# A change to a kernel

A Trainium2 kernel in raw Bass. Each change is traced through the code before it is run; then its result is given, and at the end why.

## The inputs

The reference program's inputs, by name, type and shape:

~~~text
x: float32 [128, 128, 64]
adj: float32 [128, 128, 128]
nodemask: float32 [128, 128]
L0_gnn_W1: float32 [128, 192]
L0_gnn_b1: float32 [192]
L0_gnn_W2: float32 [192, 64]
L0_gnn_b2: float32 [64]
L1_gnn_W0: float32 [64, 128]
L1_gnn_b0: float32 [128]
L1_gnn_W1: float32 [128, 128]
L1_gnn_b1: float32 [128]
L1_gnn_W2: float32 [128, 128]
L1_gnn_b2: float32 [128]
L1_gnn_Wout: float32 [128, 64]
L1_gnn_bout: float32 [64]
L2_gnn_weight: float32 [64, 64]
L2_gnn_bias: float32 [64]
L2_gnn_gamma: float32 [64]
L2_gnn_beta: float32 [64]
L3_gnn_t: float32 []
L3_gnn_W1: float32 [128, 64]
L3_gnn_b1: float32 [64]
L3_gnn_W2: float32 [64, 64]
L3_gnn_b2: float32 [64]
L3_gnn_E1: float32 [128, 64]
L3_gnn_be1: float32 [64]
L3_gnn_E2: float32 [64, 1]
L3_gnn_be2: float32 [1]
~~~

## The kernel

This version passes the check below. Parts that the changes do not touch are left out, as marked.

~~~python
import concourse.bass as bass
from concourse import mybir
from contextlib import ExitStack
F32 = mybir.dt.float32
F16 = mybir.dt.float16
I32 = mybir.dt.int32
ALU = mybir.AluOpType
ACT = mybir.ActivationFunctionType
AX = mybir.AxisListType
def gnn_stack_kernel(nc, a, out):
    B, N, F = a["x"].shape
    H = a["L0_gnn_W2"].shape[0]
    D1 = a["L1_gnn_W0"].shape[1]
    GS = 4
    NG = B // GS
# ... lines 16 to 18 left out
    SS = 3
# ... lines 20 to 29 left out
    NXC = B * F // XC
    GX = XC // F
    ctx = ExitStack()
    with ctx:
        def sb(name, shape, dt=F32):
            return ctx.enter_context(nc.sbuf_tensor(name, shape, dt))
        def sem(name):
            return ctx.enter_context(nc.semaphore(name))
        x = sb("x_all", [N, B * F])
        adjT = sb("adjT_all", [N, B * N])
# ... lines 40 to 79 left out
        nm_in = sb("nm_in", [B, N])
        nm = sb("nm", [N, B])
        rcnt = sb("rcnt", [N, 1])
        cnt_col = sb("cnt_col", [N, 1])
        bn6 = sb("bn6", [N, B, 6])
        var = sb("var", [N, B])
        dif = sb("dif", [N, B])
        msum = sb("msum", [N, B])
        std = sb("std", [N, B])
        rstd = sb("rstd", [N, B])
        nmr = sb("nmr", [N, B])
# ... lines 91 to 94 left out
        work = sb("work", [N, 2 * (B * F + 4 * XC)], F16)
        y = work[:, 0:2 * B * F].bitcast(F32)
        tmp = work[:, 2 * B * F:].bitcast(F32).rearrange("p (a c) -> p a c", c=XC)
        places = [0]
        def place(size):
            places[0] += size
            assert places[0] <= 2 * (B * F + 4 * XC)
            return work[:, places[0] - size:places[0]]
        onehot = place(2 * CH)
        onehot2 = place(SS * N)
        rs = place(2 * GS * CH).rearrange("p (u q t j) -> p u q t j", u=2, q=GS, t=SC)
        rs2 = place(2 * GS * SS * N).rearrange("p (u q t j) -> p u q t j", u=2, q=GS, t=SS)
        hostT = place(4 * GS * N).bitcast(F32).rearrange("p (u j) -> p u j", u=2)
        rankT = place(GS * N)
        acc2 = place(4 * SS * H).bitcast(F32).rearrange("p (u c) -> p u c", u=2)
# ... lines 110 to 128 left out
        chunks = sb("chunks", [1, B], I32)
# ... lines 130 to 135 left out
        acc = sb("acc", [N, 4, SU * H])
# ... lines 137 to 139 left out
        SLOT = (1, 3, 4, 6)
# ... lines 141 to 144 left out
        ss = sb("ss", [N, B])
# ... lines 146 to 148 left out
        bank += [ctx.enter_context(nc.psum_tensor(f"bank{n}", [N, 512], F32)) for n in range(4, 8)]
# ... lines 150 to 202 left out
        def layernorm_std(act, n):
            act.wait_ge(s_var64, n)
            nc.scalar.activation(std[:, :], var[:, :], ACT.Sqrt, bias=eps_col[:, 0:1], scale=1.0 / F)\
# ... lines 206 to 224 left out
        with nc.Block() as block:
# ... lines 226 to 269 left out
            def _(pe):
# ... lines 271 to 274 left out
                nc.tensor.matmul(bank[1][:, 0:B], ones[:, :], nm[:, :], start=True, stop=True).then_inc(s_cnt, 1)
            @block.vector
            def _(dve):
                v = nc.vector
                steps = [0]
                def settled(ins):
                    steps[0] += 1
                    ins.then_inc(s_vstep, 1)
                    dve.wait_ge(s_vstep, steps[0])
                v.memset(wmax[:, :], 0.0)
                v.memset(hT0[F:F + 1, :, :], 1.0)
                for m in (l2w, l3w2):
                    v.memset(m[0:F, F:2 * F], 0.0)
                    v.memset(m[F:2 * F, 0:F], 0.0)
                v.memset(l3w1[:, 0:F], 0.0)
                v.memset(l3w1[:, 2 * F:3 * F], 0.0)
                v.memset(wac[F:F + 1, H:2 * H], 0.0)
                def x_stats(n):
                    dve.wait_ge(s_x[n], 16)
                    for b in range(n * B // 4, (n + 1) * B // 4):
                        last = stats(b)
                    last.then_inc(s_bn, 1)
                x_stats(0)
                x_stats(1)
                dve.wait_ge(s_w0, ALL_W0)
                settled(v.tensor_tensor(wac[0:F, 0:H], w1a[:, :], w1b[:, :], ALU.add))
                v.tensor_copy(wac[0:F, H:2 * H], w1b[:, :])
                settled(v.tensor_scalar(wac[:, 0:H], wac[:, 0:H], -1.0, None, ALU.mult))
                v.tensor_reduce(wmax[0:F + 1, :], wac[:, :], AX.X, ALU.max, apply_absolute_value=True)\
                 .then_inc(s_wmax, 1)
                x_stats(2)
                dve.wait_ge(s_nmT, 1)
                v.tensor_copy(nm[:, :], bank[0][:, 0:B]).then_inc(s_nm, 1)
                dve.wait_ge(s_cnt, 1)
                settled(v.tensor_reduce(cnt_col[:, :], bank[1][:, 0:B], AX.X, ALU.add))
                v.reciprocal(rcnt[:, :], cnt_col[:, :])
                dve.wait_ge(s_wall, 1)
                settled(v.tensor_scalar(wmax_all[:, :], wmax_all[:, :], 2.0 ** -60, None, ALU.max))
                settled(v.tensor_scalar(wexp[:, :].bitcast(I32), wmax_all[:, :].bitcast(I32), 0x7F800000, None,
                                        ALU.bitwise_and))
                v.tensor_scalar(unscale[:, :], wexp[:, :], -(2.0 ** -8), None, ALU.mult)
                settled(v.reciprocal(wscale[:, :], wexp[:, :]))
                settled(v.tensor_scalar(wscale[:, :], wscale[:, :], 2.0 ** 8, None, ALU.mult))
                settled(v.tensor_scalar(wac[:, :], wac[:, :], wscale[0:F + 1, :], None, ALU.mult))
                dve.wait_ge(s_const, 1)
                v.tensor_copy(slot_key[:, :], key_i[:, :])
                v.tensor_copy(row16[:, :], row_i[:, :])
                v.tensor_scalar(row_slots[:, :], row_i[0:1, :], -float(SS), None, ALU.mult)
                v.tensor_scalar(cand[:, :], cand_i[:, :], float(SC), None, ALU.mult)
                x_stats(3)
                dve.wait_ge(s_bn, 4)
                layernorm_scales(dve, 1)
        s_adjTp = sem("adj_transposed")
        s_sg = sem("sign_made")
        s_mask = sem("mask_made")
        s_rank = sem("ranks_made")
        s_rs = sem("ranks_copied")
        s_deg = sem("degree_row_copied")
        s_dc = sem("degree_columns_made")
        s_rows = sem("rows_per_candidate_made")
        s_sum = sem("rows_per_candidate_summed")
        s_nop = sem("slot_count_step")
        s_n = sem("slot_counts_ready")
        s_st = sem("first_host_rows_made")
        s_first = sem("first_host_rows_copied")
        s_host = sem("host_rows_ready")
        s_rkT = sem("transposed_ranks_made")
        s_rankT = sem("transposed_ranks_copied")
        s_hr = sem("host_ranks_made")
        s_hostT = sem("host_ranks_copied")
        s_rs2 = sem("host_slot_ranks_made")
        s_h = sem("h_normalised")
        s_hTp = sem("h_transposed")
        s_hT = sem("h_transpose_copied")
        s_AC = sem("AC_product_made")
        s_hi = sem("AC_high_part_made")
        s_lo = sem("AC_low_part_made")
        s_acc0 = sem("sum_initialised")
        s_G = sem("onehot_chunk_made")
        s_D = sem("onehot_difference_made")
        s_G2 = sem("shared_onehot_made")
# ... lines 356 to 362 stand in the diff
        s_hmT = sem("sum_transpose_copied")
        s_W2 = sem("layer0_update_made")
        s_x0 = sem("x_updated_layer0")
        s_bn0 = sem("layer1_stats_made")
        pT, pU, pSmall = bank[6][:, 0:2 * N], bank[7][:, 0:F], bank[7][:, F:F + GS * NC]
        pA3, pDeg, pH, pAC = bank[5], bank[4], bank[4], bank[6]
        def unit(pair, first, count):
            return slots[:, pair * SU * SW:(pair + 1) * SU * SW].rearrange("p (t c) -> p t c", c=SW)[:, first:first + count, 0:H]
        def known(v):
            return isinstance(v, int)
        def pe_adj(pe, g, p, use):
            pe.wait_ge(s_adj[p], use * 16 + 16)
            pe.wait_ge(s_hostT, g)
            for q in range(GS):
                last = nc.tensor.transpose(pA3[:, q * N:(q + 1) * N], adj_in[:, p, q * N:(q + 1) * N], ident[:, :])
            last.then_inc(s_adjTp, 1)
        def pe_h(pe, g):
            for q in range(GS):
                last = nc.tensor.transpose(pH[0:F, q * N:(q + 1) * N], h0[:, q * F:(q + 1) * F], ident[:, :])
            last.then_inc(s_hTp, 1)
        def pe_rank(pe, g, p):
            pe.wait_ge(s_mask, g + 1)
            if known(g) and g == 0:
                pe.wait_ge(s_hT, 1)
            nc.tensor.matmul(pA3[:, :], rankw[:, :], mask[:, p, :], start=True, stop=True)
            nc.tensor.matmul(pDeg[F:F + 1, :], ones16[:, 0:1], mask[:, p, :], start=True, stop=True)\
              .then_inc(s_rank, 1)
        def pe_degrees(pe, g, p):
            pe.wait_ge(s_mask, g + 1)
            pe.wait_ge(s_host, g)
            for q in range(GS):
                last = nc.tensor.matmul(pSmall[:, q:q + 1], mask[:, p, q * N:(q + 1) * N], ones16[:, 0:1],
                                        start=True, stop=True)
            last.then_inc(s_dc, 1)
        def pe_sum_rows(pe, g):
            pe.wait_ge(s_rows, g + 1)
            nc.tensor.matmul(pSmall, ones16[:, :], rows_or[:, :, :].rearrange("p q c -> p (q c)"),
                             start=True, stop=True).then_inc(s_sum, 1)
        def pe_first_rows(pe, g):
            pe.wait_ge(s_n, g + 1)
            nc.tensor.matmul(pSmall[:, 0:GS], before16[:, :], pieces[:, :], start=True, stop=True).then_inc(s_st, 1)
        def pe_rank_nodes(pe, g, p):
            pe.wait_ge(s_rs, g + 1)
            for q in range(GS):
                last = nc.tensor.matmul(pA3[:, q * N:(q + 1) * N], mask[:, p, q * N:(q + 1) * N], rankw[:, :],
                                        start=True, stop=True)
            last.then_inc(s_rkT, 1)
        def pe_host_ranks(pe, g, p):
            pe.wait_ge(s_rankT, g + 1)
            pe.wait_ge(s_host, g + 1)
            pe.wait_ge(s_deg, g + 1)
            nc.tensor.matmul(pA3[:, :].rearrange("p (q j) -> p q j", q=GS), ones16[0:1, :],
                             row_slots[:, :].unsqueeze(1).broadcast_to([1, GS, N]), start=True, stop=False)
            for q in range(GS):
                cols = slice(q * N, (q + 1) * N)
                nc.tensor.matmul(pA3[:, cols], rankT[:, cols], host[:, p, cols], start=False, stop=(q == GS - 1))
            for q in range(GS):
                cols = slice(q * N, (q + 1) * N)
                last = nc.tensor.matmul(pH[:, cols], host[:, p, cols], ident16[:, :], start=True, stop=True)
            last.then_inc(s_hr, 1)
        def pe_ac(pe, b, g, p, q):
            pe.wait_ge(s_hT, g + 1)
            pe.wait_ge(s_hi, b)
            if not (known(b) and b < 4):
                pe.wait_ge(s_hmT, b - 3)
            nc.tensor.matmul(pAC[:, 0:2 * H], hT0[:, p, q * N:(q + 1) * N], wac[:, :], start=True, stop=True)\
              .then_inc(s_AC, 1)
        def pe_transpose_sum(pe, b, g, p, q):
            pe.wait_ge(s_hm, b + 1)
            pe.wait_ge(s_hostT, g + 1)
            if not (known(b) and b + 4 > B):
                pe.wait_ge(s_hi, b + 4)
            else:
                pe.wait_ge(s_hmT, b)
            part = hostT[:, p, q * N:(q + 1) * N]
            pair = acc[:, q, 0:2 * H].rearrange("p (t h) -> p t h", t=2)
            for t in range(2):
                nc.tensor.matmul(pT[:, 0:N], pair[:, t, 0:N], ident[:, :], start=(t == 0), stop=False, is_transpose=True)
            nc.tensor.matmul(pT[:, 0:N], hm2[:, q % 2, 0:N], part, start=False, stop=True)
            for t in range(2):
# ... lines 443 to 446 left out
        def pe_update(pe, b, g, p, q):
# ... lines 448 to 450 left out
            if known(b) and b == 0:
# ... lines 452 to 454 left out
        def pe_seeds(pair, count, node, q):
            for t in range(0, count, SB):
                n = min(SB, count - t)
                for e, part in enumerate((ac_hi, ac_lo)):
                    nc.tensor.matmul(unit(pair, t, n), node, part[:, q, 0:H].unsqueeze(1).broadcast_to([N, n, H]),
                                     start=(e == 0), stop=False)
        def pe_gathers(pair, count, hot, q, seeded=True):
            for t in range(count):
                for e, part in enumerate((ac_hi, ac_lo)):
                    last = nc.tensor.matmul(unit(pair, t, 1), hot(t), part[:, q, H:2 * H].unsqueeze(1),
# ... lines 465 to 473 left out
        def pe_next_half(k, q, at):
            pe_gathers((q + k) % 2, SU, lambda t: onediff[:, ds(at + (k * SU + t) * N, N)], q, seeded=False)\
                .then_inc(s_done[k], 1)
        def pe_slots(pe, b, g, u, q, regs, halfway, between):
            cnt, prev, pos, later = regs
            def next_chunk():
                pe.reg_mov(prev, cnt)
                pe.reg_add(cnt, cnt, 1)
                pe.reg_alu(pos, pos, CH, ALU.bitwise_xor)
                return pe.snap(pos, min_val=0, max_val=CH)
            pe.wait_ge(s_lo, b + 1)
            pe.wait_ge(s_n, g + 1)
            n = pe.value_load(chunks[0:1, ds(b, 1)], min_val=1, max_val=NC + 1)
            at = next_chunk()
            if not (known(b) and b == 0):
                pe.wait_ge(s_free[1], prev)
            pe_half(pe, 0, q, at, cnt)
            if not (known(b) and b == 0):
                pe.wait_ge(s_free2, b)
            pe_half(pe, 1, q, at, cnt)
            halfway()
            with pe.Fori(0, n):
                at = next_chunk()
                pe.reg_add(later, later, 1)
                pe.wait_ge(s_D, later)
                pe.wait_ge(s_free[0], prev)
                pe_next_half(0, q, at)
                pe.wait_ge(s_free[1], prev)
                pe_next_half(1, q, at)
            between()
            pe.wait_ge(s_host, g + 1)
            pe.wait_ge(s_free[0], cnt)
            pe_seeds(q % 2, SS, host[:, u, q * N:(q + 1) * N], q)
            pe.wait_ge(s_G2, b + 1)
            pe_gathers(q % 2, SS, lambda t: onehot2[:, t * N:(t + 1) * N], q).then_inc(s_done2, 1)
        def around(i, body, *more):
            for u in range(2):
                g = 2 * i + u
                for q in range(GS):
                    nxt = None if known(g) and g == NG - 1 else g + 1
                    body(8 * i + 4 * u + q, g, u, q, nxt, 1 - u, i if u == 0 else i + 1)
        def all_iterations(eng, body, prefetch_back_edge=False):
            around(0, body)
            with nc.Fori(1, NI - 1, engines=bass.OrderedEngineSet([eng.engine]),
                         hint_back_edge=prefetch_back_edge) as i:
                around(i, body)
            around(NI - 1, body)
        def group_of(b, g, u, q, back):
            r = q - back
            if 0 <= r < GS:
                return g, u, r
            return (g - 1, 1 - u, r + GS) if r < 0 else (g + 1, 1 - u, r - GS)
        def act_adj(act, g, p):
            act.wait_ge(s_adjTp, g + 1)
            nc.scalar.activation(adjT[:, ds(g * (GS * N), GS * N)], pA3[:, :], ACT.Copy)
            nc.scalar.activation(sgn[:, :], pA3[:, :], ACT.Sign).then_inc(s_sg, 1)
            act.wait_ge(s_sg, g + 1)
            nc.scalar.activation(mask[:, p, :], sgn[:, :], ACT.Relu).then_inc(s_mask, 1)
        def act_hT(act, g, p):
            act.wait_ge(s_hTp, g + 1)
            nc.scalar.activation(hT0[0:F, p, :], pH[0:F, :], ACT.Copy).then_inc(s_hT, 1)
        def act_h(act, g):
            act.wait_ge(s_hTp, g)
            for q in range(GS):
                last = nc.scalar.activation(h0[:, q * F:(q + 1) * F], x[:, ds((g * GS + q) * F, F)], ACT.Relu,
                                            bias=nmr[:, ds(g * GS + q, 1)], scale=rstd[:, ds(g * GS + q, 1)])
            last.then_inc(s_h, 1)
        def act_rank(act, g, p):
            act.wait_ge(s_rank, g + 1)
            for t in range(SC):
                last = nc.scalar.activation(rs[:, p, :, t, :], pA3[:, :].rearrange("p (q j) -> p q j", q=GS),
                                            ACT.Copy, bias=-float(t))
            last.then_inc(s_rs, 1)
        def act_rank_nodes(act, g):
            act.wait_ge(s_rkT, g + 1)
            act.wait_ge(s_first, g + 1)
            for q in range(GS):
                cols = slice(q * N, (q + 1) * N)
                last = nc.scalar.activation(rankT[:, cols], pA3[:, cols], ACT.Identity, bias=shift[:, q:q + 1])
            last.then_inc(s_rankT, 1)
# ... lines 554 to 560 stand in the diff
                                            ACT.Copy, bias=-float(t))
            last.then_inc(s_rs2, 1)
        def act_degrees(act, g, p, updates):
            act.wait_ge(s_rank, g + 1)
            if updates is not None:
                act.wait_ge(s_W2, updates)
            nc.scalar.activation(hmTb[F:F + 1, p, :], pDeg[F:F + 1, :], ACT.Copy).then_inc(s_deg, 1)
        def act_ac(act, b, q):
            act.wait_ge(s_AC, b + 1)
            if not (known(b) and b < 2):
                act.wait_ge(s_lo, b - 1)
                act.wait_ge(s_acc0, b - 1)
            nc.scalar.activation(ac32[:, q % 2, :], pAC[:, 0:2 * H], ACT.Copy)
            nc.scalar.activation(ac_hi[:, q, :], pAC[:, 0:2 * H], ACT.Copy).then_inc(s_hi, 1)
        def act_pads(act, b, g, p, q):
            act.wait_ge(s_n, g + 1)
            act.wait_ge(s_hi, b + 1)
            if not (known(b) and b < 4):
                act.wait_ge(s_hm, b - 3)
# ... lines 580 to 585 stand in the diff
            nc.scalar.activation(hmTb[0:H - N, p, q * N:(q + 1) * N], pT[0:H - N, N:2 * N], ACT.Copy,
                                 scale=unscale[0:H - N, 0:1]).then_inc(s_hmT, 1)
        def dve_rows(dve, g):
            v = nc.vector
            dve.wait_ge(s_dc, g + 1)
            v.tensor_scalar(degp[:, :], pSmall[:, 0:GS], float(SS - 1), None, ALU.add).then_inc(s_nop, 1)
            dve.wait_ge(s_nop, 12 * g + 1)
            v.tensor_tensor(over[:, :, :], degp[:, :].unsqueeze(2).broadcast_to([N, GS, NC]),
                            cand[:, :].unsqueeze(1).broadcast_to([N, GS, NC]), ALU.subtract).then_inc(s_nop, 1)
            dve.wait_ge(s_nop, 12 * g + 2)
            v.tensor_scalar(over_i[:, :, :], over[:, :, :], float(SS - 1), float(DIV), ALU.max, ALU.mult)\
             .then_inc(s_nop, 1)
            dve.wait_ge(s_nop, 12 * g + 3)
            v.tensor_scalar(rows_i[:, :, :], over_i[:, :, :], SH, None, ALU.arith_shift_right).then_inc(s_nop, 1)
            dve.wait_ge(s_nop, 12 * g + 4)
            v.tensor_copy(rows_or[:, :, :], rows_i[:, :, :]).then_inc(s_rows, 1)
        def dve_counts(dve, g, p):
            v = nc.vector
            dve.wait_ge(s_sum, g + 1)
            v.tensor_scalar(over[:, :, :], pSmall.rearrange("p (q c) -> p q c", q=GS), float(N), None, ALU.is_gt)\
             .then_inc(s_nop, 1)
            dve.wait_ge(s_nop, 12 * g + 5)
            v.tensor_reduce(nfull[:, :], over[:, :, :], AX.X, ALU.add).then_inc(s_nop, 1)
            dve.wait_ge(s_nop, 12 * g + 6)
            v.tensor_scalar(chunks[:, ds(g * GS, GS)], nfull[0:1, :], 1.0, None, ALU.add)
            v.tensor_scalar(own[:, :], nfull[:, :], float(SC), float(SC * MINC), ALU.mult, ALU.add).then_inc(s_nop, 1)
            dve.wait_ge(s_nop, 12 * g + 7)
            v.tensor_tensor(left[:, :], degp[:, :], own[:, :], ALU.subtract).then_inc(s_nop, 1)
            dve.wait_ge(s_nop, 12 * g + 8)
            v.tensor_scalar(left_i[:, :], left[:, :], float(SS - 1), float(DIV), ALU.max, ALU.mult).then_inc(s_nop, 1)
            dve.wait_ge(s_nop, 12 * g + 9)
            v.tensor_scalar(pieces_i[:, :], left_i[:, :], SH, None, ALU.arith_shift_right).then_inc(s_nop, 1)
            dve.wait_ge(s_nop, 12 * g + 10)
            v.tensor_copy(pieces[:, :], pieces_i[:, :])
            v.scalar_tensor_tensor(out=pad[:, :], in0=pieces_i[:, :], scalar=-float(SS), in1=left[:, :],
                                   op0=ALU.mult, op1=ALU.add).then_inc(s_nop, 1)
            dve.wait_ge(s_nop, 12 * g + 11)
            v.tensor_scalar(neg_pad[:, p, :], pad[:, :], -float(SS - 1), 1.0 / SU, ALU.add, ALU.mult).then_inc(s_n, 1)
        def dve_first_rows(dve, g, p):
            dve.wait_ge(s_st, g + 1)
            dve.wait_ge(s_host, g)
            nc.vector.tensor_copy(start[:, :], pSmall[:, 0:GS])
            nc.vector.tensor_tensor(end[:, :], pSmall[:, 0:GS], pieces[:, :], ALU.add)
            nc.vector.scalar_tensor_tensor(out=shift[:, :], in0=pSmall[:, 0:GS], scalar=float(SS), in1=own[:, :],
                                           op0=ALU.mult, op1=ALU.subtract).then_inc(s_first, 1)
            dve.wait_ge(s_first, g + 1)
            for q in range(GS):
                nc.vector.tensor_scalar(host[:, p, q * N:(q + 1) * N], row16[:, :], start[:, q:q + 1], None, ALU.is_ge)
        def dve_host_rows(dve, g, p):
            for q in range(GS):
                last = nc.vector.tensor_scalar(past[:, q * N:(q + 1) * N], row16[:, :], end[:, q:q + 1], None, ALU.is_ge)
            last.then_inc(s_nop, 1)
            dve.wait_ge(s_nop, 12 * g + 12)
            nc.vector.tensor_tensor(host[:, p, :], host[:, p, :], past, ALU.subtract).then_inc(s_host, 1)
        def dve_onehot(dve, ranks, key, pos):
            dve.reg_alu(pos, pos, CH, ALU.bitwise_xor)
            at = dve.snap(pos, min_val=0, max_val=CH)
            nc.vector.tensor_scalar(onehot[:, ds(at, CH)], ranks.rearrange("p t j -> p (t j)"),
                                    slot_key[:, ds(key, 1)], None, ALU.is_equal).then_inc(s_G, 1)
        def dve_shared_onehot(dve, g, u, q):
            dve.wait_ge(s_rs2, g + 1)
            nc.vector.tensor_scalar(onehot2, rs2[:, u, q, :, :].rearrange("p t j -> p (t j)"),
                                    slot_key[:, 0:1], None, ALU.is_equal).then_inc(s_G2, 1)
        def dve_difference(dve, pos, old):
            at, at_old = (dve.snap(r, min_val=0, max_val=CH) for r in (pos, old))
            nc.vector.tensor_tensor(onediff[:, ds(at, CH)], onehot[:, ds(at, CH)], onehot[:, ds(at_old, CH)],
                                    ALU.subtract).then_inc(s_D, 1)
        def dve_half(k, q):
            sums = acc[:, q, :].rearrange("p (t h) -> p t h", t=SU)
            nc.vector.scalar_tensor_tensor(out=sums, in0=unit((q + k) % 2, 0, SU), scalar=0.0, in1=sums,
                                           op0=ALU.min, op1=ALU.add).then_inc(s_free[k], 1)
        def dve_slots(dve, b, g, u, q, regs, halfway, late):
            cnt, prev, pos, old, count_reg = regs
            n = dve.snap(count_reg, min_val=1, max_val=NC + 1)
            dve.wait_ge(s_acc0, b + 1)
            dve.reg_mov(prev, cnt)
            dve.reg_add(cnt, cnt, 1)
            with dve.Fori(0, n) as c:
                dve.reg_mov(old, pos)
                dve_onehot(dve, rs[:, u, q, :, :], c + 1, pos)
                dve.reg_mov(prev, cnt)
                dve.reg_add(cnt, cnt, 1)
                dve.wait_ge(s_G, cnt)
                dve_difference(dve, pos, old)
                dve.wait_ge(s_done[0], prev)
                dve_half(0, q)
                dve.wait_ge(s_done[1], prev)
                dve.wait_ge(s_free[0], prev)
                dve_half(1, q)
            halfway()
            dve.wait_ge(s_done[0], cnt)
            dve.wait_ge(s_free[1], prev)
            dve_half(0, q)
            dve_shared_onehot(dve, g, u, q)
            dve.wait_ge(s_done[1], cnt)
            dve.wait_ge(s_free[0], cnt)
            dve_half(1, q)
            if not (known(b) and b == B - 1):
                g1, p1, q1 = group_of(b, g, u, q, -1)
                dve.wait_ge(s_rs, g1 + 1)
                dve_onehot(dve, rs[:, p1, q1, :, :], 0, pos)
# ... lines 687 to 697 stand in the diff
            dve.wait_ge(s_W2, b + 1)
            nc.vector.tensor_tensor(xb, pU, xb, ALU.add).then_inc(s_x0, 1)
            if not (known(b) and b == 0):
                stats(b - 1)
        def pool_low(pool, b, q):
            pool.wait_ge(s_hi, b + 1)
            nc.gpsimd.tensor_tensor(ac_lo[:, q, :], ac32[:, q % 2, :], ac_hi[:, q, :], ALU.subtract)\
              .then_inc(s_lo, 1)
        def pool_sum(pool, b, g, q, total, first):
            pool.wait_ge(s_n, g + 1)
            n = pool.value_load(chunks[0:1, ds(b, 1)], min_val=1, max_val=NC + 1)
            pool.reg_add(total, total, n)
            pool.wait_ge(s_free2, b + 1)
# ... lines 711 to 716 stand in the diff
            pool.wait_ge(s_half, b + 1)
            nc.gpsimd.tensor_tensor(hm2[:, q % 2, :], shared[:, 0:H], shared[:, 2 * H:3 * H], ALU.add).then_inc(s_hm, 1)
        with nc.Block() as block:
            @block.sync
            def _(sp):
                with sp.Fori(1, NI) as i:
                    for p in range(2):
                        sp.wait_ge(s_adjTp, 2 * i + p - 1)
                        load_adj(sp, 2 * i + p, p)
            @block.tensor
            def _(pe):
                regs = [pe.alloc_register(f"pe_{r}")
                        for r in ("own_chunk", "own_chunk_before", "onehot_place", "difference")]
                pe.reg_mov(regs[0], 0)
                pe.reg_mov(regs[2], 0)
                pe.reg_mov(regs[3], 0)
                pe.wait_ge(s_h, 1)
                pe_adj(pe, 0, 0, 0)
                pe_h(pe, 0)
                pe_rank(pe, 0, 0)
                pe_degrees(pe, 0, 0)
                pe_ac(pe, 0, 0, 0, 0)
                pe_sum_rows(pe, 0)
                pe_ac(pe, 1, 0, 0, 1)
                pe_first_rows(pe, 0)
                pe_rank_nodes(pe, 0, 0)
                pe_host_ranks(pe, 0, 0)
                def step(b, g, u, q, nxt, p, use):
                    if not (known(b) and b + 2 >= B):
                        pe_ac(pe, b + 2, *group_of(b, g, u, q, -2))
                    def halfway():
                        if nxt is not None:
                            if q == 0:
                                pe_adj(pe, nxt, p, use)
                            if q == 1:
                                pe.wait_ge(s_h, nxt + 1)
                                pe_sum_rows(pe, nxt)
                                pe_h(pe, nxt)
                            if q == 2:
                                pe_first_rows(pe, nxt)
                            if q == 3:
                                pe.wait_ge(s_first, nxt + 1)
                        if not (known(b) and b < 2):
                            pe_update(pe, b - 2, *group_of(b, g, u, q, 2))
                    def between():
                        if not (known(b) and b < 1):
                            pe_transpose_sum(pe, b - 1, *group_of(b, g, u, q, 1))
                        if nxt is not None:
                            if q == 0:
                                if not (known(b) and b < 2):
                                    pe.wait_ge(s_x0, b - 1)
                                pe_degrees(pe, nxt, p)
                                pe_rank(pe, nxt, p)
                            if q == 2:
                                pe_rank_nodes(pe, nxt, p)
                            if q == 3:
                                pe_host_ranks(pe, nxt, p)
                    pe_slots(pe, b, g, u, q, regs, halfway, between)
                all_iterations(pe, step)
                pe_transpose_sum(pe, B - 1, NG - 1, 1, 3)
                pe_update(pe, B - 2, NG - 1, 1, 2)
                pe_update(pe, B - 1, NG - 1, 1, 3)
            @block.scalar
            def _(act):
                act_h(act, 0)
                act_adj(act, 0, 0)
                act_hT(act, 0, 0)
                act_h(act, 1)
                act_rank(act, 0, 0)
                act_degrees(act, 0, 0, None)
                act_ac(act, 0, 0)
                act_ac(act, 1, 1)
# ... lines 789 to 795 stand in the diff
                        if q == 2:
                            act_degrees(act, nxt, p, None if known(nxt) and nxt < 2 else GS * nxt - GS)
                        if q == 3:
# ... lines 799 to 804 stand in the diff
                        if q == 0:
                            act_adj(act, nxt, p)
                        if q == 1:
                            act_hT(act, nxt, p)
                    if q == 1 and not (known(g) and g + 2 >= NG):
                        act_h(act, g + 2)
                    if not (known(b) and b < 1):
                        act_sum(act, b - 1, *group_of(b, g, u, q, 1)[1:])
# ... lines 813 to 818 stand in the diff
                regs = [dve.alloc_register(f"dve_{r}")
                        for r in ("own_chunk", "own_chunk_before", "onehot_place", "onehot_place_before", "later_chunks")]
                dve.reg_mov(regs[0], 0)
                dve.reg_mov(regs[2], 0)
                dve_rows(dve, 0)
                dve_counts(dve, 0, 0)
                dve_first_rows(dve, 0, 0)
                dve_host_rows(dve, 0, 0)
                dve.wait_ge(s_rs, 1)
                dve_onehot(dve, rs[:, 0, 0, :, :], 0, regs[2])
                dve.wait_ge(s_n, 1)
                dve.reg_load(regs[4], chunks[0:1, 0:1])
                def step(b, g, u, q, nxt, p, use):
                    def halfway():
                        if not (known(b) and b < 2):
                            dve_update(dve, b - 2)
                        if nxt is not None and q == 3:
                            dve_host_rows(dve, nxt, p)
                    def late():
                        if nxt is not None:
                            if q == 0:
                                dve_rows(dve, nxt)
                            if q == 1:
                                if not (known(b) and b < 2):
                                    dve.wait_ge(s_W2, b - 1)
                                dve_counts(dve, nxt, p)
                            if q == 2:
                                dve.wait_ge(s_W2, b - 1)
                                dve_first_rows(dve, nxt, p)
                    dve_slots(dve, b, g, u, q, regs, halfway, late)
                all_iterations(dve, step, prefetch_back_edge=True)
                for b in range(B - 2, B):
                    dve_update(dve, b)
                dve.wait_ge(s_x0, B)
                stats(B - 1).then_inc(s_bn0, 1)
            @block.gpsimd
            def _(pool):
                total = pool.alloc_register("pool_differences")
                first = pool.alloc_register("pool_next_difference")
                pool.reg_mov(total, 0)
                pool_low(pool, 0, 0)
                pool_low(pool, 1, 1)
                def step(b, g, u, q, nxt, p, use):
                    if not (known(b) and b + 2 >= B):
                        pool_low(pool, b + 2, (q + 2) % GS)
                    pool_sum(pool, b, g, q, total, first)
                all_iterations(pool, step)
        s_hn1 = [sem(f"l1_h_normalised{u}") for u in range(2)]
        s_p1 = [sem(f"l1_stage_done{u}") for u in range(2)]
        s_c1 = [sem(f"l1_stage_copied{u}") for u in range(2)]
        s_t1 = [sem(f"l1_update_step{u}") for u in range(2)]
        s_bn1 = sem("layer2_stats_made")
        ST = 7
        s_one = sem("l1_ones_set")
        h1 = work[:, 0:4 * GS * (F + 1)].bitcast(F32).rearrange("p (u q f) -> p u q f", u=2, q=GS)
        aggT = work[0:F + 1, 4 * GS * (F + 1):4 * GS * (F + 1) + 4 * GS * N].bitcast(F32)\
            .rearrange("p (u j) -> p u j", u=2)
        def norm_h1(u, b, q):
            ins = nc.scalar.activation(h1[:, u, q, 0:F], x[:, ds((b + q) * F, F)], ACT.Relu,
                                       bias=nmr[:, ds(b + q, 1)], scale=rstd[:, ds(b + q, 1)])
            if q == GS - 1:
                ins.then_inc(s_hn1[u], 1)
        def l1_bank(u, st):
            return bank[4 * u + (2 if st == ST - 1 else st % 2)]
        def norm_graph(s_done, u, b, q, last):
            ins = nc.scalar.activation(hn[:, u, SLOT[q] * F:(SLOT[q] + 1) * F], x[:, ds((b + q) * F, F)], ACT.Relu,
                                       bias=nmr[:, ds(b + q, 1)], scale=rstd[:, ds(b + q, 1)])
            if last:
                ins.then_inc(s_done, 1)
        def grp(u, i):
            return 2 * i + u
        with nc.Block() as block:
            @block.tensor
            def _(pe):
                turn = [pe.alloc_register(f"l1_turn{u}") for u in range(2)]
                for u in range(2):
                    pe.reg_mov(turn[u], 1)
                pe.wait_ge(s_w, ALL_W)
                pe.wait_ge(s_one, 1)
                with pe.Fori(0, NI) as i:
                    for st in range(ST):
                        for u in range(2):
# ... lines 901 to 903 left out
                            if st == 0:
                                pe.wait_ge(s_hn1[u], turn[u])
                                pe.reg_add(turn[u], turn[u], 1)
# ... lines 907 to 924 left out
            def _(act):
# ... lines 926 to 930 left out
                def group_pair(i, more):
                    for st in range(ST):
                        for u in range(2):
# ... lines 934 to 936 left out
                            if st == 0:
                                nc.scalar.activation(aggT[:, u, :], ps[0:F + 1, :], ACT.Copy).then_inc(s_c1[u], 1)
                            elif st in (1, 3, 5):
                                nc.scalar.activation(hid[:, u, :], ps[:, :], ACT.Relu).then_inc(s_c1[u], 1)
# ... lines 941 to 956 left out
            def _(dve):
# ... lines 958 to 961 left out
                def pair_stats(i, first, count):
                    for e in range(first, first + count):
# ... lines 964 to 1013 left out
        def following(i, u):
            if u == 0:
                return i, 1
            return None if known(i) and i == NI - 1 else (i + 1, 0)
        def preceding(i, u):
            if u == 1:
                return i, 0
            return None if known(i) and i == 0 else (i - 1, 1)
        with nc.Block() as block:
            @block.tensor
            def _(pe):
                def neighbours(i, u):
                    pe.wait_ge(s_hn2[u], i + 1)
                    for q in range(GS):
                        odd = q % 2
                        first = (SLOT[q] - odd) * F
                        last = nc.tensor.matmul(bank[4 * u][:, (q // 2) * N:(q // 2 + 1) * N],
                                                hn[:, u, first:first + 2 * F],
# ... lines 1032 to 1034 left out
                def product(i, u):
                    pe.wait_ge(s_aggs2[u], i + 1)
                    if not (known(i) and i == 0):
# ... lines 1038 to 1142 left out
        with nc.Block() as block:
# ... lines 1144 to 1159 left out
            def _(dve):
# ... lines 1161 to 1186 left out
                def scale(c):
# ... lines 1188 to 1193 left out
                for c in range(AHEAD):
                    scale(c)
                for c in range(NXC):
                    if c + AHEAD < NXC:
                        scale(c + AHEAD)
# ... lines 1199 to 1207 left out
            def _(act):
# ... lines 1209 to 1216 left out
                for c in range(NXC):
                    act.wait_ge(s_yb, c + 1)
                    for b in range(c * GX, (c + 1) * GX):
                        yb = y[:, b * F:(b + 1) * F]
                        last = act.activation(yb, yb, ACT.Relu, scale=nm[:, b:b + 1])
# ... lines 1222 to 1257 left out
        with nc.Block() as block:
            @block.tensor
            def _(pe):
# ... lines 1261 to 1278 left out
                def product(i, u):
                    pe.wait_ge(s_tanh[u], i + 1)
                    if not (known(i) and i == 0):
# ... lines 1282 to 1317 left out
            def _(dve):
# ... lines 1319 to 1322 left out
                def update(i, u):
                    if not (known(i) and i == 0):
# ... lines 1325 to 1372 left out
~~~

## The check

Each version is built for the chip and then run in the instruction-level simulator with its race detector on. The run must end, and the outputs must be finite and agree with the reference within bounds. A version can fail by a data race, a semaphore race, a deadlock, NaN or inf, wrong values, a read of memory that it has not written, or a refusal by the build. The simulator fills memory that was never written with NaN and refuses most reads of bytes that still belong to an earlier tile. The race detector takes semaphore waits and drains, with what follows from them, as order. Queue order serves between TensorE's matmuls and transposes, except in the row-tile case below; on another engine it does not order a compute instruction's write after an earlier compute instruction's read, whatever the distance. It also counts as data races, when nothing orders them, two engines on one PSUM bank and 32-partition quadrant, reads included; two matmuls from different row tiles of one tiling mode into one bank and quadrant; and two Pool instructions in which different Q7 cores both read or both write the same 16 partitions, the cores being counted from each operand's start partition. A wait on an engine's compute instruction covers its earlier compute instructions. Most reads of SBUF or PSUM bytes last written under another tensor's name are refused, padding included.

## Change 1, to the kernel above

~~~diff
--- before.py
+++ after.py
@@ -356,7 +356,7 @@
         s_done = [sem(f"own_half{k}_gathered") for k in range(2)]
         s_free = [sem(f"own_half{k}_summed") for k in range(2)]
         s_done2 = sem("shared_slots_gathered")
-        s_free2 = sem("shared_slots_cut")
+        s_free2 = sem("shared_slots_summed")
         s_half = sem("neighbour_sums_paired")
         s_hm = sem("neighbour_sum_ready")
         s_T = sem("sum_transposed")
@@ -554,7 +554,8 @@
         def act_host_ranks(act, g, p):
             act.wait_ge(s_hr, g + 1)
             nc.scalar.activation(ranks2, pA3[:, :], ACT.Copy)
-            nc.scalar.activation(hostT[:, p, :], pH[:, :], ACT.Copy).then_inc(s_hostT, 1)
+            nc.scalar.activation(hostT[:, p, :], pH[:, :], ACT.Copy, scale=-1.0).then_inc(s_hostT, 1)
+        def act_host_slots(act, g, p):
             act.wait_ge(s_hostT, g + 1)
             for t in range(SS):
                 last = nc.scalar.activation(rs2[:, p, :, t, :], ranks2.rearrange("p (q j) -> p q j", q=GS),
@@ -580,6 +581,12 @@
             nc.scalar.activation(acc[:, q, :].rearrange("p (t h) -> p t h", t=SU),
                                  ac32[:, q % 2, 0:H].unsqueeze(1).broadcast_to([N, SU, H]), ACT.Relu,
                                  scale=neg_pad[:, p, q:q + 1]).then_inc(s_acc0, 1)
+        def act_shared(act, b, q):
+            if not (known(b) and b < 2):
+                act.wait_ge(s_hm, b - 1)
+            act.wait_ge(s_done2, b + 1)
+            nc.scalar.activation(acc2[:, q % 2, :].rearrange("p (t h) -> p t h", t=SS), unit(q % 2, 0, SS),
+                                 ACT.Relu, scale=-1.0).then_inc(s_free2, 1)
         def act_sum(act, b, p, q):
             act.wait_ge(s_T, b + 1)
             nc.scalar.activation(hmTa[:, q % 2, :], pT[:, 0:N], ACT.Copy, scale=unscale[:, 0:1])
@@ -687,11 +694,6 @@
                 dve.wait_ge(s_n, g1 + 1)
                 dve.reg_load(count_reg, chunks[0:1, ds(b + 1, 1)])
             late()
-            if not (known(b) and b < 2):
-                dve.wait_ge(s_hm, b - 1)
-            dve.wait_ge(s_done2, b + 1)
-            nc.vector.tensor_scalar(acc2[:, q % 2, :].rearrange("p (t h) -> p t h", t=SS), unit(q % 2, 0, SS),
-                                    0.0, None, ALU.min).then_inc(s_free2, 1)
         def dve_update(dve, b):
             xb = x[:, ds(b * F, F)]
             dve.wait_ge(s_x0, b)
@@ -711,6 +713,9 @@
             if not (known(b) and b == B - 1):
                 pool.reg_add(first, total, 1)
                 pool.wait_ge(s_D, first)
+            else:
+                pool.reg_add(first, total, B)
+                pool.wait_ge(s_free[1], first)
             nc.gpsimd.tensor_tensor(acc[:, q, 0:2 * H], acc[:, q, 0:2 * H], acc[:, q, 2 * H:4 * H], ALU.add)
             shared = acc2[:, q % 2, :]
             nc.gpsimd.tensor_tensor(shared[:, 0:H], shared[:, 0:H], shared[:, H:2 * H], ALU.add).then_inc(s_half, 1)
@@ -789,7 +794,10 @@
                 act_pads(act, 0, 0, 0, 0)
                 act_rank_nodes(act, 0)
                 act_host_ranks(act, 0, 0)
+                act_host_slots(act, 0, 0)
                 def step(b, g, u, q, nxt, p, use):
+                    if not (known(b) and b == 0):
+                        act_shared(act, b - 1, (q + 3) % GS)
                     if nxt is not None:
                         if q == 1:
                             act_rank(act, nxt, p)
@@ -799,6 +807,8 @@
                             act_rank_nodes(act, nxt)
                     if not (known(b) and b + 2 >= B):
                         act_ac(act, b + 2, (q + 2) % GS)
+                    if q == 0 and not (known(g) and g == 0):
+                        act_host_slots(act, g, u)
                     if not (known(b) and b + 1 >= B):
                         act_pads(act, b + 1, *group_of(b, g, u, q, -1))
                     if nxt is not None:
@@ -813,6 +823,7 @@
                     if nxt is not None and q == 3:
                         act_host_ranks(act, nxt, p)
                 all_iterations(act, step)
+                act_shared(act, B - 1, 3)
                 act_sum(act, B - 1, 1, 3)
             @block.vector
             def _(dve):
~~~

### Trace

1. Hunks in order.
 - `s_free2` gets a new label only.
 - `act_host_ranks` writes `hostT` with scale -1. Its tail, the `rs2` copies, becomes `act_host_slots`.
 - New `act_shared`: ACT reads `unit(q % 2, 0, SS)` in PSUM, writes `acc2[:, q % 2]`, increments `s_free2`.
 - `dve_slots` loses the same cut and its waits `s_hm >= b-1` and `s_done2 >= b+1`.
 - `pool_sum` gains, for b = B-1, a wait on `s_free[1] >= total+B`.
 - ACT's prologue gets `act_host_slots(0)`. Step b begins with `act_shared(b-1)`. Step q=0 of groups above 0 gets `act_host_slots(g, u)`. The tail gets `act_shared(B-1, 3)`.

2. Values. The old cut was min(x, 0); the new one is Relu(-x) = -min(x, 0). Pool only adds the three slots, so `hm2` is exactly negated. The printed reader multiplies `hm2` by `part = hostT[...]`, now negated too, so the product is unchanged. `rs2` comes from `ranks2`, not `hostT`, so the ranks keep their sign. The second-half matmul in `pe_transpose_sum` is left out.

3. Operands. ScalarE may read PSUM and write fp32 SBUF. The scale is an immediate, and Relu is already used on this engine. `acc2` keeps its name and shape. Nothing here for the build to refuse.

4. Does Pool still see the finished own sums? `s_free2` no longer follows `dve_half(1, q)`. For b < B-1 Pool waits `s_D >= total+1`. `s_D` rises n times per graph, so total+1 is the first difference of graph b+1, queued on DVE after both final halves of b. A wait on it covers them. For B-1, `s_free[1]` rises n+1 times per graph, so total+B is exactly the last `dve_half(1)`. With n=1 in every graph, total=B and the wait is 2B, the true final count.

5. PSUM slots. For b with q=0, shared slots lie in pair 0 and final half 1 in pair 1. PE starts b+1 with half 0 in pair 1 after `s_free[1] >= prev`, and half 1 in pair 0 after `s_free2 >= b+1`, now ACT's read. DVE reads pair 0 again only after a `s_done[1]` that follows this wait. Before the shared gather, PE waits `s_free[0] >= cnt`, so DVE has left pair 0. ACT shares no slot bank with PE or DVE at any time.

6. `acc2` and `hm2`. `act_shared(b)` waits `s_hm >= b-1`, which is `pool_sum(b-2)` finished in the same half. Pool's `hm2` write for b overwrites that of b-2, read by PE in step b-1's `between`. Pool's `s_D` wait (for B-1, `s_free[1]`) follows DVE's wait on `s_done[1]` of b, later in PE's queue than that read.

7. Removed `s_done2` wait on DVE: may `dve_shared_onehot(b)` overwrite `onehot2` while PE gathers for b-1? Just before it stands `dve.wait_ge(s_done[0], cnt)`, an increment from PE's step b, after the shared gather of b-1. That orders the write. For `onehot` and `onediff`, `s_done[1] >= cnt` at the end of each graph covers PE's reads and, through PE's `s_D` waits, DVE's own difference reads. The onehot for b+1 already stood ahead of the removed waits.

8. Bank 7 was guarded indirectly as well: `late()` reads `pSmall`, and the old `s_free2` followed `late()` and preceded PE's next `pe_update`, which writes `pU` in bank 7. What holds now?
 - After q=0 (`dve_rows`), PE at q=1 runs `pe_sum_rows`, waiting `s_rows`, before `pe_update`.
 - After q=1 (`dve_counts`), PE at q=2 waits `s_n` in `pe_first_rows` first.
 - After q=2 (`dve_first_rows`), PE at q=3 has `pe.wait_ge(s_first, nxt + 1)` first.
 - After q=3, `late()` does nothing.
 DVE's `pU` read for b-2 in `halfway` precedes its final halves of b, and PE waits `s_free[1] >= prev` at b+1. Each bank use keeps a wait.

9. Removed `s_hm` wait on DVE: `acc[:, q]` is reused after four graphs. `act_pads(b)` waits `s_hm >= b-3`, and DVE waits `s_acc0 >= b+1`. ACT's earlier `act_sum(b-4)` waited `s_T` for PE's read, and DVE's old writes come through Pool's `s_D` wait. Closed without the removed line.

10. `ranks2` now lives longer, to step q=0 of the next group. Between its write and read stand on ACT only the `hostT` copy, `act_shared` and `act_ac`, writing `hostT`, `acc2`, `ac32`, `ac_hi`. Its definition is left out. The next write, in `act_host_ranks` at q=3, is a write after a read on ACT, which queue order does not cover. The chain is `s_rs2` to DVE, `s_G2` to PE, `s_done2` to `act_shared` at q=1, before q=3. The same chain covers reuse of `rs2`. `act_host_slots` itself waits `s_hostT >= g+1`, covering the `ranks2` write.

11. Deadlock: ACT step b now first needs `s_done2 >= b`, PE's gather in step b-1. Does that gather need anything later on ACT?
 - PE step b-1 uses `pe_ac(b+1)`: `s_hi >= b+1` from ACT step b-2, `s_hmT >= b-2` from the same step.
 - `s_free2 >= b-1` comes at the head of ACT step b-1.
 - `pe_transpose_sum(b-2)` needs `s_hi >= b+2`, ACT step b-1, and `s_hm >= b-1`: Pool needs `s_free2 >= b-1` and the first difference of b-1, whose `s_acc0 >= b` is from ACT step b-2.
 - Group work at b-1: q=0 `s_mask`, q=2 `s_rs` (ACT q=1), q=3 `s_rankT` and `s_deg`, all issued by ACT no later than step b-1.

12. Moved `rs2` at q=0: DVE of b waits `s_rs2 >= g+1`. Before it ACT needs `s_done2 >= b` (group g-1's ranks), then `act_ac(b+2)`: `s_AC >= b+3`, at the head of PE step b, `s_lo >= b+1` and `s_acc0 >= b+1` from earlier steps. No cycle. PE needs `s_free2 >= b` for half 1, also ahead of it.

13. First and last trips. b=0 skips `act_shared`; b=1 runs `act_shared(0, 0)` with no `s_hm` wait. A middle step b=12 reads q=3 of graph 11, pair 1, and waits `s_hm >= 10`. At B-1, PE's `pe_transpose_sum(B-2)` needs `s_free2 >= B-1`, given at the head of ACT's last step. The tail runs `act_shared(B-1, 3)`, then Pool sums, PE transposes and `act_sum` follows. Counts match.

14. Weighing: the riskiest effect is step 8's loss of order between DVE's `pSmall` reads and PE's bank 7 writes, closed by the `s_rows`, `s_n` and `s_first` waits. The riskiest new access is ACT's slot read, closed by `pe.wait_ge(s_free2, b)`. Own sums are guarded by `s_D` and the new `s_free[1]` wait. What remains is the unprinted definition of `ranks2` and the second-half matmul. The forecast is a pass.

Verdict before the run: it passes the check (chance of passing: 88 in 100).

### Result

The version passed the check. It also gave the right result on a Trainium2 chip.

## Why change 1 passed

A near version failed with a data race:

~~~text
RaceCondition: Single-core race (core 0)
READ(acc) without proper synchronization with prior op WRITE(acc) which is DVE instruction #2300, but this READ is only synchronized with DVE instructions through #2299.
[cut]
~~~

From that version to this one:

~~~diff
--- before.py
+++ after.py
@@ -714,4 +714,7 @@
                 pool.reg_add(first, total, 1)
                 pool.wait_ge(s_D, first)
+            else:
+                pool.reg_add(first, total, B)
+                pool.wait_ge(s_free[1], first)
             nc.gpsimd.tensor_tensor(acc[:, q, 0:2 * H], acc[:, q, 0:2 * H], acc[:, q, 2 * H:4 * H], ALU.add)
             shared = acc2[:, q % 2, :]
~~~

The weak place is the last graph's `acc` sum on Pool. DVE used to increment `s_free2` after its final `dve_half(1, q)`, so Pool's wait on it also covered the own sums. `s_free2` now comes from ACT. That wait reaches DVE no further than through `s_done2`, PE's `s_G2` wait and `dve_shared_onehot`, which is issued before the final `dve_half(1, q)`.

For earlier graphs, `pool.wait_ge(s_D, first)` waits for a difference of the next graph, queued behind that half. For b = B-1 no such difference exists. There `pool.wait_ge(s_free[1], first)` with `total + B` closes the gap: `s_free[1]` rises n + 1 times per graph, so this is its final value.

The near version lacks only this branch. Pool reads `acc` while synchronized with DVE only through #2299. The unsynchronized write, #2300, is likely the final `dve_half(1, q)`, and #2299 likely the shared one-hot; the message does not name the Pool instruction.

The deciding rule comes from the check as described: a wait on an engine's compute instruction covers its earlier compute instructions, not later ones.

The trace in hindsight. The forecast was right. Step 4 decided it: it asked whether Pool still sees the own sums once `s_free2` leaves DVE, and counted `total + B` as the last `dve_half(1)`. Recounted, n + 1 increments per graph over B graphs give that value. The near version's race on `acc` confirms that the wait is needed.

Step 5's "ACT shares no slot bank with PE or DVE at any time" rests on the left-out layout of `slots`; its waits order accesses by pair, but which banks a pair fills is not printed. Steps 2 and 10 flagged the unprinted second-half matmul and the definition of `ranks2`. The pass settles these doubts for the checker, and the chip gave the right result.

To carry over. When a semaphore's increment moves to another engine, list every buffer its waiters relied on it to cover, and trace each afresh. Check the last trip separately where the substitute wait depends on a next item that does not exist.
